# A change to a kernel

A Trainium2 kernel in Tile for eight cores. Each change is traced through the code before it is run; then its result is given, and at the end why.

## The inputs

From the reference program:

~~~python
kernel_name = 'mk_conv_preact_d2_conv_nchw32_ba6612'
_drawn_inputs = setup_float32
def setup_float32(seed: int = 0):
    np.random.seed(seed)
    _w = jnp.asarray
    def _rec_inputs():
        import jax
        import jax.numpy as jnp
        _gk = jax.random.key(0)
        x = -0.0001546 + 1 * jax.random.normal(jax.random.fold_in(_gk, 1), (8, 32, 512, 512), jnp.float32)
        return x
    x = _rec_inputs()
    def _L0_conv_setup():
        import jax, jax.numpy as jnp
        import numpy as np
        from jax import lax
        S_X = 0.05
        S_W = 0.01
        S_OUT = 0.1
        QMIN, QMAX = (-128.0, 127.0)
        N, C_IN, H, W = (16, 32, 512, 512)
        C_OUT, KH, KW = (32, 3, 3)
        def _quantize(v, scale):
            return jnp.clip(jnp.round(v / scale), QMIN, QMAX)
        key = jax.random.key(0)
        kx, kw, kb = jax.random.split(key, 3)
        x = jax.random.normal(kx, (N, C_IN, H, W), dtype=jnp.float32)
        weight = jax.random.normal(kw, (C_OUT, C_IN, KH, KW), dtype=jnp.float32) * 0.02
        bias = jax.random.normal(kb, (C_OUT,), dtype=jnp.float32) * 0.1
        return {'x': x, 'weight': weight, 'bias': bias}
    _L0_conv_all = _L0_conv_setup()
    _L0_conv_in = {k: v for k, v in _L0_conv_all.items() if k in ('weight', 'bias', )}
    del _L0_conv_all
    def _L1_conv_setup():
        import jax, jax.numpy as jnp
        import numpy as np
        K = 5
        def _adaptive_pool_matrix(size: int, k: int) -> jnp.ndarray:
            P = np.zeros((k, size), np.float32)
            for i in range(k):
                s = i * size // k
                e = -(-(i + 1) * size // k)
                P[i, s:e] = 1.0 / (e - s)
            return jnp.asarray(P)
        key = jax.random.key(0)
        k1, k2, k3 = jax.random.split(key, 3)
        B, Cin, Cout, H, W = (8, 32, 32, 256, 256)
        x = jax.random.normal(k1, (B, Cin, H, W), jnp.float32)
        conv_w = jax.random.normal(k2, (Cout, Cin), jnp.float32) * (1.0 / np.sqrt(Cin))
        conv_b = jax.random.normal(k3, (Cout,), jnp.float32) * 0.01
        return {'x': x, 'conv_w': conv_w, 'conv_b': conv_b}
    _L1_conv_all = _L1_conv_setup()
    _L1_conv_in = {k: v for k, v in _L1_conv_all.items() if k in ('conv_w', 'conv_b', )}
    del _L1_conv_all
    return {
        "x": x,
        "L0_conv_weight": _L0_conv_in["weight"],
        "L0_conv_bias": _L0_conv_in["bias"],
        "L1_conv_conv_w": _L1_conv_in["conv_w"],
        "L1_conv_conv_b": _L1_conv_in["conv_b"],
    }
def setup_float32(seed=0):
    import zlib
    import numpy as np
    out = dict(_drawn_inputs(seed))
    spreads = {}
    factors = {}
    for name, (base, spread) in spreads.items():
        noise = np.random.default_rng([zlib.crc32(name.encode()), seed]).standard_normal(out[name].shape)
        drawn = base * np.exp(spread * noise) if base else spread * noise
        out[name] = jnp.asarray(drawn.astype(out[name].dtype))
    for name, factor in factors.items():
        out[name] = (out[name] * factor).astype(out[name].dtype)
    return out
def setup_inputs():
    return {k: jnp.asarray(v).astype(jnp.bfloat16) for k, v in setup_float32(0).items()}
~~~

## The kernel

This version passes the check below.

~~~python
import contextlib
import numpy as np
import ml_dtypes
import concourse.bass as bass
from concourse import mybir
from concourse.libnrt import PhysicalAddress, get_dma_mask_from_physical
A = mybir.AluOpType
AF = mybir.ActivationFunctionType
BF = mybir.dt.bfloat16
F32 = mybir.dt.float32
F16 = mybir.dt.float16
POOL = mybir.EngineType.Pool
SP = mybir.EngineType.SP
PE = mybir.EngineType.PE
ACT = mybir.EngineType.Activation
DVE = mybir.EngineType.DVE
AX = mybir.AxisListType.X
NS = 8
NR = 8
W = 512
RPC = 64
NJ = 17
OFS = 1536.0
XB = 4
RING = 12
NLAND = 3
LAG = 0
OB = 6
def input_shard_spec():
    return {}
def _win(k):
    return k * 512 // 5, -(-(k + 1) * 512 // 5)
def _rank_windows(rank):
    ws = [k for k in range(5) if _win(k)[0] < (rank + 1) * RPC and _win(k)[1] > rank * RPC]
    assert 1 <= len(ws) <= 2
    return ws
OVS = [((b * 512 // 5) % RPC + 2) // 4 for b in range(1, 5)]
def _constants():
    p = np.arange(128)
    r, c = p // 32, p % 32
    h, R, c8 = p // 64, (p % 64) // 8, p % 8
    k = {}
    k["dl"] = (c[:, None] == c[None, :]).astype(np.float32)
    cs = (c[:, None] == np.arange(32)[None, :]).astype(np.float32)
    k["cs"] = np.stack([cs, cs * (r >= 2)[:, None], cs * (r < 2)[:, None]], 1).astype(ml_dtypes.bfloat16)
    k["dg"] = (c[:, None] // 2 == c[None, :] // 2).astype(np.float32)
    sel = np.zeros((32, 4, 128), np.float32)
    for g in range(4):
        sel[g * 8 + c8, g, p] = 1
    k["sel"] = sel
    rw = np.zeros((NR, 128, NJ, 64), np.float32)
    ov = np.zeros((NR, 128, 4, 32), np.float32)
    map2 = np.zeros((NR, 12, 27), np.float32)
    hw2 = 1.0 / (2 * 512 * 512)
    for rank in range(NR):
        ws = _rank_windows(rank)
        for j in range(NJ):
            for rr in range(4):
                row = 4 * j - 2 + rr
                if not 0 <= row < RPC:
                    continue
                g = rank * RPC + row
                for ch in range(32):
                    for gi, kw in enumerate(ws):
                        if _win(kw)[0] <= g < _win(kw)[1]:
                            rw[rank, rr * 32 + ch, j, gi * 32 + ch] = 1
                    if sum(_win(kw)[0] <= g < _win(kw)[1] for kw in ws) == 2:
                        ov[rank, rr * 32 + ch, OVS.index(j), ch] = 1
        for gi, kh in enumerate(ws):
            for kw in range(5):
                area = (_win(kh)[1] - _win(kh)[0]) * (_win(kw)[1] - _win(kw)[0])
                map2[rank, gi * 5 + kw, (4 - kh) * 5 + kw] = 1.0 / area
        map2[rank, 10, 25] = hw2
        map2[rank, 11, 26] = hw2
    k["rw"] = np.concatenate([rw.reshape(NR, 128, -1), ov.reshape(NR, 128, -1)], 2).astype(ml_dtypes.bfloat16)
    k["map2"] = map2.reshape(NR * 12, 27)
    map1 = np.zeros((NR, 2, 2), np.float32)
    map1[:, 0, 0] = hw2
    map1[:, 1, 1] = hw2
    map1 = map1.reshape(NR * 2, 2)
    k["map1"] = map1
    mk = np.ones((NR, 128, 8), np.float32)
    mk[0, :64, 1] = 0
    mk[7, 64:, 2] = 0
    mk[0, :, 3] = 0
    mk[7, :, 4] = 0
    mk[0, (R < 2) & (h == 0), 5] = 0
    mk[7, (R >= 6) & (h == 1), 6] = 0
    k["mk"] = mk
    slo = np.zeros((128, 32, 4), np.float32)
    shi = np.zeros((128, 32, 4), np.float32)
    for pp in range(128):
        if r[pp] >= 2:
            slo[pp, c[pp], r[pp] - 2] = 1
        else:
            shi[pp, c[pp], r[pp] + 2] = 1
    k["slh"] = np.stack([slo.reshape(128, 128), shi.reshape(128, 128)], 1).astype(ml_dtypes.bfloat16)
    m8 = np.zeros((128, 8, 4), np.float32)
    rm = np.zeros((128, 2, 128), np.float32)
    for pp in range(128):
        for ro in range(4):
            if 0 <= R[pp] - ro < 5:
                m8[pp, c8[pp], ro] = 1
        for u in range(2):
            rm[:, u, pp] = (r + 4 * u == R[pp])
    k["m8"] = m8.astype(ml_dtypes.bfloat16)
    k["rm"] = rm.astype(ml_dtypes.bfloat16)
    wm = np.zeros((128, 2, 5), np.float32)
    wm[r % 2 == 0, 0] = 1
    wm[r % 2 == 1, 1] = 1
    k["wm"] = wm
    return k
def kernel(tc, ins, outs):
    nc = tc.nc
    x, out = ins["x"], outs[0]
    V, S, T, G = nc.vector, nc.scalar, nc.tensor, nc.gpsimd
    pid = nc.sync.partition_id()
    pida = nc.scalar.partition_id()
    pidg = nc.gpsimd.partition_id()
    groups = [list(range(8))]
    kc = {n: nc.inline_tensor(np.ascontiguousarray(a), name="c_" + n) for n, a in _constants().items()}
    with (
        tc.sbuf_pool(name="const", bufs=1) as cp,
        tc.sbuf_pool(name="xp", bufs=XB) as xp_,
        tc.sbuf_pool(name="work", bufs=2) as wk,
        tc.sbuf_pool(name="small", bufs=2) as sm,
        tc.psum_pool(name="psc", bufs=4) as psc,
        tc.psum_pool(name="pso", bufs=1) as pso,
        tc.psum_pool(name="psw", bufs=1) as psw,
        tc.psum_pool(name="pss", bufs=1) as pss,
        contextlib.ExitStack() as late,
    ):
        setup = contextlib.ExitStack()
        tp = setup.enter_context(tc.sbuf_pool(name="setup", bufs=1))
        st = {}
        def base_of(eng):
            return {id(nc.sync): pid, id(nc.scalar): pida, id(nc.gpsimd): pidg}[id(eng)] * RPC
        def load_x(n, parts, engs, rows=range(4)):
            if n not in st:
                st[n] = dict(xt=xp_.tile([128, NJ + 2, W], BF, name="xt"))
            xt = st[n]["xt"]
            step = 16 // parts
            for a in range(0, 16, step):
                for r in rows:
                    eng = engs[r % len(engs)]
                    own = x[n, :, bass.ds(base_of(eng), RPC), :].rearrange("c (j r) w -> r c j w", r=4)
                    j0 = (1 if r >= 2 else 2) + a
                    eng.dma_start(out=xt[32 * r:32 * r + 32, j0:j0 + step, :], in_=own[(r + 2) % 4][:, a:a + step, :])
            if 3 not in rows:
                return
            eng = engs[-1]
            base = base_of(eng)
            htop = ((base + 508) & 511).with_bounds(min_val=0, max_val=508)
            hbot = ((base + 64) & 511).with_bounds(min_val=0, max_val=508)
            top = x[n, :, bass.ds(htop, 4), :].rearrange("c r w -> r c w")
            bot = x[n, :, bass.ds(hbot, 4), :].rearrange("c r w -> r c w")
            eng.dma_start(out=xt[64:128, 0, :], in_=top[0:2])
            eng.dma_start(out=xt[0:64, 1, :], in_=top[2:4])
            eng.dma_start(out=xt[64:128, NJ, :], in_=bot[0:2])
            eng.dma_start(out=xt[0:64, NJ + 1, :], in_=bot[2:4])
        warm = cp.tile([1, 1], F32, name="warm")
        V.memset(warm[:], 1.0)
        S.activation(warm[:], warm[:], AF.Sqrt)
        load_x(0, 2, [nc.scalar, nc.sync])
        load_x(1, 2, [nc.sync])
        def cload(name, shape, dt, src=None, pool=cp):
            t = pool.tile(shape, dt, name="k_" + name)
            nc.gpsimd.dma_start(out=t[:], in_=kc[name][:] if src is None else src)
            return t
        w0b = tp.tile([32, 32, 9], BF, name="w0b")
        nc.gpsimd.dma_start(out=w0b[:], in_=ins["L0_conv_weight"][:].rearrange("o i a b -> o i (a b)"))
        cs = cload("cs", [128, 3, 32], BF)
        dl = cload("dl", [128, 128], F32)
        w1b = tp.tile([32, 32], BF, name="w1b")
        nc.gpsimd.dma_start(out=w1b[:], in_=ins["L1_conv_conv_w"][:])
        b01 = tp.tile([32, 2], BF, name="b01")
        nc.gpsimd.dma_start(out=b01[:, 0:1], in_=ins["L0_conv_bias"][:].rearrange("(o a) -> o a", a=1))
        nc.gpsimd.dma_start(out=b01[:, 1:2], in_=ins["L1_conv_conv_b"][:].rearrange("(o a) -> o a", a=1))
        dg = cload("dg", [128, 128], F32)
        map1 = cload("map1", [16, 2], F32)
        sel = cload("sel", [32, 4, 128], F32, None, tp)
        rm = cload("rm", [128, 2, 128], BF, None, tp)
        mk = cload("mk", [128, 8], F32, kc["mk"][bass.ds(pidg, 1), :, :].rearrange("a p f -> (a p) f"))
        map2 = cload("map2", [96, 27], F32)
        m8 = cload("m8", [128, 8, 4], BF)
        wm = cload("wm", [128, 2, 5], F32)
        slh = cload("slh", [128, 2, 128], BF)
        rw = cload("rw", [128, NJ * 64 + 128], BF, kc["rw"][bass.ds(pidg, 1), :, :].rearrange("a p m -> (a p) m"))
        wlo = cp.tile([128, 3, 32], F16, name="wlo")
        whi = cp.tile([128, 3, 32], F16, name="whi")
        bias2 = cp.tile([128, 1], F32, name="bias2")
        wfb = cp.tile([128, 4, 4, 8], F32, name="wfb")
        wtab = cp.tile([32, 4, 128], BF, name="wtab")
        wtr = cp.tile([128, 2, 4, 128], BF, name="wtr")
        X2 = [cp.tile([128, 40], BF, name=f"X{i}") for i in range(2)]
        bv = cp.tile([128, 4], F32, name="bv")
        def setup_l0(between):
            wq = tp.tile([32, 288], F32, name="wq")
            MG = 12582912.0
            V.tensor_scalar(wq[:], w0b[:].rearrange("o i t -> o (i t)"), 100.0, MG, A.mult, A.add)
            V.tensor_scalar(wq[:], wq[:], MG, -128.0, A.subtract, A.max)
            V.tensor_scalar(wq[:], wq[:], 127.0, None, A.min)
            sb3 = tp.tile([32, 3], F32, name="sb3")
            V.tensor_reduce(sb3[:, 0:1], wq[:], AX, A.add)
            V.tensor_copy(sb3[:, 1:3], b01[:])
            wq4 = tp.tile([32, 9, 4, 32], F32, name="wq4")
            for r in range(4):
                V.tensor_copy(wq4[:, :, r, :], wq[:].rearrange("o (i t) -> o t i", t=9))
            between()
            psx = psc.tile([128, 512], F32, name="pC")
            for t in range(9):
                T.matmul(psx[:, t * 32:(t + 1) * 32], wq4[:, t, :, :].rearrange("o r i -> o (r i)"), dl[0:32, 0:32], start=True, stop=True)
            for kh in range(3):
                V.tensor_copy(wlo[32 * kh:32 * kh + 32, :, :], psx[32 * kh:32 * kh + 32, kh * 96:kh * 96 + 96].rearrange("p (k o) -> p k o", k=3))
                V.tensor_copy(whi[32 * kh + 32:32 * kh + 64, :, :], psx[32 * kh + 32:32 * kh + 64, kh * 96:kh * 96 + 96].rearrange("p (k o) -> p k o", k=3))
            psx = psc.tile([128, 512], F32, name="pC")
            T.matmul(psx[:, 0:2], dl[0:32, :], sb3[:, 0:2], start=True, stop=True)
            btmp = tp.tile([128, 1], F32, name="btmp")
            V.tensor_scalar(btmp[:], psx[:, 0:1], -0.005 * OFS, OFS, A.mult, A.add)
            V.scalar_tensor_tensor(bias2[:], psx[:, 1:2], 10.0, btmp[:], A.mult, A.add)
            return sb3
        w1f4 = tp.tile([32, 4, 32], F32, name="w1f4")
        def setup_l1a():
            for r in range(4):
                V.tensor_copy(w1f4[:, r, :], w1b[:])
            psx = psc.tile([128, 512], F32, name="pC")
            T.matmul(psx[:, 0:32], w1f4[:].rearrange("o r i -> o (r i)"), dl[0:32, 0:32], start=True, stop=True)
            psy = psc.tile([128, 512], F32, name="pC")
            T.matmul(psy[:], w1f4[:].rearrange("o r i -> o (r i)"), sel[:].rearrange("o a p -> o (a p)"), start=True, stop=True)
            V.memset(wfb[:], 0.0)
            for t in X2:
                V.memset(t[:], 0.0)
            return psx, psy
        def setup_l1b(sb3, psx, psy):
            for r in range(4):
                V.tensor_copy(wfb[32 * r:32 * r + 32, :, r, :], psx[32 * r:32 * r + 32, 0:32].rearrange("p (g c) -> p g c", g=4))
            V.tensor_copy(wtab[:].rearrange("i a p -> i (a p)"), psy[0:32, :])
            for u in range(2):
                V.tensor_tensor(wtr[:, u, :, :], psy[:].rearrange("i (a p) -> i a p", a=4), rm[:, u, :].unsqueeze(1).to_broadcast([128, 4, 128]), A.mult)
            ps = pss.tile([128, 512], F32, name="pS")
            for g in range(4):
                T.matmul(ps[:, g:g + 1], sel[:, g, :], sb3[:, 2:3], start=True, stop=True)
            V.tensor_copy(bv[:], ps[:, 0:4])
        V.memset(wlo[:], 0.0)
        V.memset(whi[:], 0.0)
        Lt = cp.tile([128, RING, 516], F16, name="Lt")
        Qt = cp.tile([128, RING, 516], F16, name="Qt")
        for t in (Lt, Qt):
            G.memset(t[:, :, 0:1], OFS)
            G.memset(t[:, :, 513:514], OFS)
        NF = 8
        Ft = [cp.tile([128, 516], BF, name=f"F{i}") for i in range(NF)]
        for t in Ft:
            G.memset(t[:, 0:2], 0.0)
            G.memset(t[:, 514:516], 0.0)
        sxw = cp.tile([128, 12], F32, name="sxw")
        sxt = cp.tile([128, 12], F32, name="sxt")
        G.memset(sxw[:], 0.0)
        G.memset(sxt[:], 0.0)
        sqs = cp.tile([128, 6], F32, name="sqs")
        junk = cp.tile([128, 4, W], BF, name="junk")
        CH = [(1, 3), (3, 7), (7, 11), (11, 15), (15, 16)]
        SG = [0, 5, 9, 13, 17, 19]
        VB = 5
        def square(xt, dst, c0, c):
            if c < 0:
                S.activation(junk[64:128, 0, :], xt[64:128, 1, :], AF.Square, accum_out=dst[64:128, c0:c0 + 1])
                S.activation(junk[0:64, 0, :], xt[0:64, NJ, :], AF.Square, accum_out=dst[0:64, c0:c0 + 1])
            else:
                a, b = CH[c]
                S.activation(junk[:, 0:b - a, :], xt[:, a + 1:b + 1, :], AF.Square, accum_out=dst[:, c0 + 1 + c:c0 + 2 + c])
        gate = cp.tile([128, 1], F32, name="gate")
        ev1 = cp.tile([16, 128], F32, name="ev1")
        ev2 = cp.tile([96, 128], F32, name="ev2")
        def gather(key, ev, pay):
            with tc.collective(replica_groups=groups, shared_outs=[ev[:]], sems=3, stream="ag" + key) as cc:
                inc = cc.remote_dma_broadcast_einops(ev[:], pay, remote_sem=cc.sems[0], repeat="R p f -> S (R p) f")
                cc.wait_inc(cc.sems[0], inc, acquire=[ev[:]])
        def new_s8(n):
            d = st[n]
            if "s8" not in d:
                d["s8"] = sm.tile([128, 12], F32, name="s8")
                V.memset(d["s8"][:, 0:6], 0.0)
        def total_half(n, k):
            xt = st[n]["xt"]
            new_s8(n)
            pT = psc.tile([128, 512], F32, name="pC")
            jobs = [(0, j + 1) for j in (range(1, 9) if k == 0 else range(9, 16))]
            total_mm(xt, pT, jobs if k == 0 else jobs + [(1, 1), (2, NJ)], True, True)
            V.tensor_reduce(st[n]["s8"][:, k:k + 1], pT[:], AX, A.add)
        def total_mm(xt, pT, jobs, first, last):
            for z, (u, j) in enumerate(jobs):
                T.matmul(pT[32 * (z % 4):32 * (z % 4) + 32, :], cs[:, u, :], xt[:, j, :],
                         start=first and z < 4, stop=last and z >= len(jobs) - 4, tile_position=(0, 32 * (z % 4)))
        def total_pe(n, c):
            d = st[n]
            xt = d["xt"]
            if "pT" not in d:
                d["pT"] = pso.tile([128, 512], F32, name=f"pO{n % 2}")
                new_s8(n)
            jobs = {1: [(0, j + 1) for j in range(1, 9)], 4: [(0, j + 1) for j in range(9, 16)] + [(1, 1), (2, NJ)]}
            if c in jobs:
                total_mm(xt, d["pT"], jobs[c] if c == 1 else jobs[4], c == 1, c == 4)
        def stats1_sq(n, c, dv=False):
            d = st[n]
            xt = d["xt"]
            if dv:
                a, b = CH[c]
                xs = xt[:, a + 1:b + 1, :]
                junkv = wk.tile([128, VB, W], BF, name="v")
                V.scalar_tensor_tensor(junkv[:, 0:b - a, :], xs, 1.0, xs, A.mult, A.mult, accum_out=d["s8"][:, 7 + c:8 + c])
            else:
                square(xt, d["s8"], 6, c)
        def stats1_send(n):
            d = st[n]
            s8 = d["s8"]
            if "pT" in d:
                V.tensor_reduce(s8[:, 0:1], d["pT"][:], AX, A.add)
            s2 = sm.tile([128, 2], F32, name="s2")
            V.tensor_reduce(s2[:], s8[:].rearrange("p (a b) -> p a b", a=2), AX, A.add)
            ps = pss.tile([128, 512], F32, name="pS")
            T.matmul(ps[0:2, 0:128], s2[:], dg[:], start=True, stop=True)
            pay = sm.tile([2, 128], F32, name="pay1")
            V.tensor_copy(pay[:], ps[0:2, 0:128])
            gather("1", ev1, pay[:])
        def stats1_var(n):
            ps = pss.tile([128, 512], F32, name="pS")
            T.matmul(ps[:, 0:2], ev1[:], map1[:], start=True, stop=True)
            q = st[n]["q"] = sm.tile([128, 16], F32, name="q1")
            variance(ps, 0, q, 1e-5)
        def stats1_recv(n):
            q = st[n]["q"]
            V.reciprocal(q[:, 1:2], q[:, 1:2])
            V.tensor_scalar(q[:, 2:3], q[:, 1:2], 20.0, None, A.mult)
            V.tensor_scalar(q[:, 3:4], q[:, 0:1], q[:, 2:3], None, A.mult)
            V.tensor_scalar(q[:, 4:9], mk[:, 0:5], q[:, 2:3], None, A.mult)
            V.tensor_scalar(q[:, 9:14], mk[:, 0:5], q[:, 3:4], OFS, A.mult, A.subtract)
        def root(q):
            S.activation(q[:, 1:2], q[:, 1:2], AF.Sqrt)
        def variance(ps, c, q, eps):
            V.tensor_copy(q[:, 0:2], ps[:, c:c + 2])
            V.scalar_tensor_tensor(q[:, 1:2], q[:, 0:1], q[:, 0:1], q[:, 1:2], A.mult, A.subtract)
            V.tensor_scalar(q[:, 1:2], q[:, 1:2], -1.0, eps, A.mult, A.add)
        def quant(n, c, move=False):
            d = st[n]
            xt, q = d["xt"], d["q"]
            a, b = SG[c], SG[c + 1]
            def clip(dst, s0, s1, o, p0, p1, q0, q1):
                while s0 < s1:
                    t = (s0 - o) % RING
                    e = min(s0 + 4, s1, s0 + RING - t)
                    V.tensor_scalar(dst[q0:q1, t:t + e - s0, 1:513], v[p0:p1, s0 - a:e - a, :], OFS - 128.0, OFS + 127.0, A.max, A.min)
                    s0 = e
            v = wk.tile([128, VB, W], F16, name="v")
            for s0, s1, k, p0, p1 in ((0, 1, 3, 64, 128), (1, 2, 1, 0, 128), (2, 17, 0, 0, 128), (17, 18, 2, 0, 128), (18, 19, 4, 0, 64)):
                lo, hi = max(s0, a), min(s1, b)
                if lo < hi:
                    V.tensor_scalar(v[p0:p1, lo - a:hi - a, :], xt[p0:p1, lo:hi, :], q[p0:p1, 4 + k:5 + k], q[p0:p1, 9 + k:10 + k], A.mult, A.subtract)
            clip(Lt, max(1, a), min(18, b), 1, 0, 128, 0, 128)
            if move:
                lo, hi = max(1, a), min(18, b)
                while lo < hi:
                    tl, th = (lo - 1) % RING, lo % RING
                    e = min(hi, lo + RING - tl, lo + RING - th)
                    nc.sync.dma_start(out=Qt[0:64, th:th + e - lo, 1:513], in_=Lt[64:128, tl:tl + e - lo, 1:513])
                    nc.sync.dma_start(out=Qt[64:128, tl:tl + e - lo, 1:513], in_=Lt[0:64, tl:tl + e - lo, 1:513])
                    lo = e
                if b > 18:
                    clip(Qt, 18, b, 1, 0, 64, 64, 128)
                return
            clip(Qt, a, min(18, b), 0, 64, 128, 0, 64)
            clip(Qt, max(1, a), b, 1, 0, 64, 64, 128)
        def blocks(c):
            return (SG[c] - 2 if c else 0), SG[c + 1] - 2
        def conv(n, j):
            d = st[n]
            c = [c for c in range(5) if blocks(c)[0] <= j < blocks(c)[1]][0]
            if ("v2", c) not in d:
                d["v2", c] = wk.tile([128, 4, W], F16, name="v2")
            ps = psc.tile([128, 512], F32, name="pC")
            for kx in range(3):
                f = dict(start=kx == 0, stop=kx == 2)
                T.matmul(ps[0:32, :], whi[:, kx, :], Qt[:, j % RING, kx:kx + 512], tile_position=(0, 0), **f)
                T.matmul(ps[32:64, :], wlo[:, kx, :], Lt[:, j % RING, kx:kx + 512], tile_position=(0, 32), **f)
                T.matmul(ps[64:96, :], whi[:, kx, :], Lt[:, j % RING, kx:kx + 512], tile_position=(0, 64), **f)
                T.matmul(ps[96:128, :], wlo[:, kx, :], Qt[:, (j + 1) % RING, kx:kx + 512], tile_position=(0, 96), **f)
            S.activation(d["v2", c][:, j - blocks(c)[0], :], ps[:], AF.Identity, bias=bias2[:], scale=0.005)
        def addx(n, c):
            d = st[n]
            xt = d["xt"]
            j0, j1 = blocks(c)
            vv = d["v2", c][:, 0:j1 - j0, :]
            V.tensor_scalar(vv, vv, OFS - 128.0, OFS + 127.0, A.max, A.min)
            V.tensor_scalar(vv, vv, OFS, 0.1, A.subtract, A.mult)
            xs = xt[:, j0 + 1:j1 + 1, :]
            V.tensor_tensor(xs, xs, vv, A.add)
            if j0 == 0:
                V.tensor_scalar(xt[:, 1, :], xt[:, 1, :], mk[:, 1:2], None, A.mult)
            if j1 == NJ:
                V.tensor_scalar(xt[:, NJ, :], xt[:, NJ, :], mk[:, 2:3], None, A.mult)
        def stats2_part(n, c):
            d = st[n]
            xt = d["xt"]
            if c == 0:
                d["pW"] = psw.tile([128, 512], F32, name="pW")
            for j in range(*blocks(c)):
                o = 64 * (j % 2)
                T.matmul(d["pW"][o:o + 64, :], rw[:, 64 * j:64 * j + 64], xt[:, j + 1, :], start=j < 2, stop=j >= NJ - 2, tile_position=(0, o))
            square(xt, sqs, 0, c)
            if c == 4:
                square(xt, sqs, 0, -1)
        def stats2_sum(n):
            d = st[n]
            psW, xt = d["pW"], d["xt"]
            pv = psc.tile([128, 512], F32, name="pC")
            for k, j in enumerate(OVS):
                T.matmul(pv[32 * k:32 * k + 32, :], rw[:, NJ * 64 + 32 * k:NJ * 64 + 32 * k + 32], xt[:, j + 1, :], start=True, stop=True, tile_position=(0, 32 * k))
            tw = sm.tile([128, 5], F32, name="tw")
            def wv(off, n_, ln):
                a = psW[:, off:off + ln]
                return bass.AP(a.tensor, a.offset, [list(a.ap[0]), [102, n_], [1, ln]])
            V.tensor_reduce(tw[:, 0:2], wv(0, 2, 103), AX, A.add)
            V.tensor_reduce(tw[:, 2:3], wv(204, 1, 104), AX, A.add)
            V.tensor_reduce(tw[:, 3:5], wv(307, 2, 103), AX, A.add)
            tot = sm.tile([128, 2], F32, name="tot")
            V.tensor_reduce(tot[:, 0:1], psW[:], AX, A.add)
            V.tensor_reduce(tot[:, 1:2], pv[:], AX, A.add)
            V.tensor_tensor(sxt[:, 10:11], tot[:, 0:1], tot[:, 1:2], A.subtract)
            for gi in range(2):
                V.tensor_tensor(sxw[:, 5 * gi:5 * gi + 5], tw[:], wm[:, gi, :], A.mult)
            V.tensor_reduce(sxt[:, 11:12], sqs[:], AX, A.add)
        def stats2_send(n):
            ps = pss.tile([128, 512], F32, name="pS")
            T.matmul(ps[0:12, 0:128], sxw[:], dl[:], start=True, stop=False)
            T.matmul(ps[0:12, 0:128], sxt[:], dg[:], start=False, stop=True)
            pay = sm.tile([12, 128], F32, name="pay2")
            V.tensor_copy(pay[:], ps[0:12, 0:128])
            gather("2", ev2, pay[:])
        def stats2_var(n):
            d = st[n]
            ps = d["ps2"] = pss.tile([128, 512], F32, name="pS")
            T.matmul(ps[:, 0:27], ev2[:], map2[:], start=True, stop=True)
            q = d["q2"] = sm.tile([128, 4], F32, name="q2")
            variance(ps, 25, q, 1e-5)
        def stats2_recv(n):
            d = st[n]
            ps, q = d["ps2"], d["q2"]
            V.reciprocal(q[:, 1:2], q[:, 1:2])
            X = X2[n % 2]
            xb = sm.tile([32, 1], F32, name="xb")
            xb2 = sm.tile([32, 2], BF, name="xb2")
            for r in range(4):
                b0, b1 = 32 * r, 32 * r + 32
                V.tensor_scalar(X[b0:b1, 5 * r:5 * r + 25], ps[b0:b1, 0:25], q[b0:b1, 0:1], q[b0:b1, 1:2], A.subtract, A.mult)
            V.tensor_scalar(xb[:], q[0:32, 0:1], q[0:32, 1:2], -1.0, A.mult, A.mult)
            V.tensor_copy(xb2[:, 0:1], xb[:])
            V.tensor_tensor(xb2[:, 1:2], xb[:], xb2[:, 0:1], A.subtract)
            wf = sm.tile([128, 128], BF, name="wf")
            V.tensor_scalar(wf[:], wfb[:].rearrange("p g r c -> p (g r c)"), q[:, 1:2], None, A.mult)
            d["X"], d["xb"], d["wf"] = X, xb2, wf
        def stats2_filters(n):
            d = st[n]
            X, xb = d["X"], d["xb"]
            ps = pss.tile([128, 512], F32, name="pS")
            for g in range(4):
                for k in range(2):
                    T.matmul(ps[:, 128 + g:129 + g], wtab[:, g, :], xb[:, k:k + 1], start=k == 0, stop=k == 1)
            for g in range(4):
                T.matmul(ps[:, g * 32:g * 32 + 20], wtr[:, 0, g, :], X[:, 20:40], start=True, stop=False)
                T.matmul(ps[:, g * 32:g * 32 + 20], wtr[:, 1, g, :], X[:, 0:20], start=False, stop=True)
            tt = sm.tile([128, 4, 20], BF, name="tt")
            fb = sm.tile([128, 4, 3], F32, name="fb")
            V.tensor_tensor(fb[:, :, 1], ps[:, 128:132], bv[:], A.add)
            V.tensor_scalar(fb[:, :, 0], fb[:, :, 1], mk[:, 5:6], None, A.mult)
            V.tensor_scalar(fb[:, :, 2], fb[:, :, 1], mk[:, 6:7], None, A.mult)
            V.tensor_tensor(tt[:], ps[:, 0:128].rearrange("p (g f) -> p g f", g=4)[:, :, 0:20], bv[:].unsqueeze(2).to_broadcast([128, 4, 20]), A.add)
            wd = sm.tile([128, 4, 5, 32], BF, name="wd")
            for g in range(4):
                V.tensor_tensor(
                    wd[:, g, :, :].rearrange("p x (c r) -> p x c r", c=8),
                    m8[:].unsqueeze(1).to_broadcast([128, 5, 8, 4]),
                    tt[:, g, :].rearrange("p (r x) -> p x r", r=4).unsqueeze(2).to_broadcast([128, 5, 8, 4]),
                    A.mult)
            d.update(fb=fb, wd=wd)
        fcnt = [0]
        def conv1(n, i, mid):
            d = st[n]
            xt, wf, fb, wd = d["xt"], d["wf"], d["fb"], d["wd"]
            kv = 0 if i == 0 else 2 if i == 7 else 1
            F = []
            po = []
            def residual(t):
                for g in range(4):
                    for h in range(2):
                        u = t ^ h
                        k0 = 64 * (1 - u)
                        T.matmul(po[h][32 * g:32 * g + 32, :], slh[k0:k0 + 64, u, 32 * g:32 * g + 32], xt[k0:k0 + 64, i + 8 * h + 1 + u, :],
                                 start=t == 0, stop=t == 1, tile_position=(k0, 32 * g))
            for g in range(4):
                if g == 2:
                    po += [pso.tile([128, 512], F32, name=f"pO{h}") for h in range(2)]
                    residual(0)
                ps = psc.tile([128, 512], F32, name="pC")
                for h in range(2):
                    for u in range(2):
                        pp = 64 * h + 32 * u
                        T.matmul(ps[pp:pp + 32, :], wf[:, 32 * g:32 * g + 32], xt[:, i + 8 * h + 1 + u, :], start=True, stop=True, tile_position=(0, pp))
                f = Ft[fcnt[0] % NF]
                fcnt[0] += 1
                S.activation(f[:, 2:514], ps[:], AF.Identity, bias=fb[:, g, kv:kv + 1], scale=1.0)
                F.append(f)
                if g in mid:
                    mid[g]()
            for dx in range(5):
                for g in (2, 3, 0, 1):
                    for h in range(2):
                        T.matmul(po[h][32 * g:32 * g + 32, :], wd[64 * h:64 * h + 64, g, dx, :], F[g][64 * h:64 * h + 64, dx:dx + 512],
                                 start=False, stop=False, tile_position=(64 * h, 32 * g))
            residual(1)
            return po
        def finish_pair(n, i, po):
            o = op_.tile([128, 2, W], BF, name="o")
            for h in range(2):
                V.tensor_copy(o[:, h, :], po[h][:])
            pend.append((n, i, o))
        scnt = [0]
        def send():
            n, i, o = pend.pop(0)
            land = lp.tile([128, 7, 2, W], BF, name="land")
            stream = f"out{scnt[0] % NLAND}"
            scnt[0] += 1
            k = scnt[0]
            with tc.collective(replica_groups=groups, shared_outs=[land[:]], sems=2, stream=stream, alternate_barrier_sems=True) as cc:
                for arm in tc.SwitchCoreId([POOL], n=128):
                    rk = arm.logical % 8
                    here = int(arm) % 128
                    chip = here // 8 * 8
                    if rk == 0:
                        cc.wait_entry_barrier(synchronizes=[land[:]])
                        cc.wait_inc(cc.sems[1], 16 * (NR - 1), acquire=[land[:]])
                    else:
                        [dst] = [chip + j for j in range(8)
                                 if PhysicalAddress.from_phys(chip + j, node_id=arm.node_id_4).to_logical() == arm.logical - rk]
                        pa = PhysicalAddress.from_phys(dst, node_id=arm.node_id_4)
                        mask = get_dma_mask_from_physical(here, dst)
                        parts = 16 // bin(mask).count("1")
                        for a in range(0, 2, 2 // parts):
                            e = a + 2 // parts
                            cc.remote_dma(land[:, rk - 1, a:e, :], o[:, a:e, :], remote_sem=cc.sems[1], pid=pa.pnc, routing_id=pa.rid,
                                          dma_engine_mask=mask, local_sem=cc.sems[0])
                        cc.wait_inc(cc.sems[0], 16, acquire_for_writing=[o[:]], block_collective=k > 8 * NS - 8)
            with tc.If(pid == 0):
                for h in range(2):
                    r0 = 4 * i + 32 * h
                    nc.sync.dma_start(out=out[n, :, r0:r0 + 4, :].rearrange("c r w -> c (r w)"), in_=o[:, h, :])
                dv = out[n].rearrange("c (m i r) w -> i r c m w", i=8, r=4)
                for r in range(4):
                    nc.sync.dma_start(out=dv[i, r, :, 2:2 * NR, :], in_=land[r::4, :, :, :].rearrange("c k b w -> c (k b) w"))
        pend = []
        with tc.manual_schedule(engines={PE, ACT, DVE, POOL, SP}):
            def first():
                for c in range(5):
                    total_pe(0, c)
                for c in (1, 2, 4, -1):
                    stats1_sq(0, c)
                for c in (0, 3):
                    stats1_sq(0, c, True)
                stats1_send(0)
            sb3 = setup_l0(first)
            psxy = setup_l1a()
            new_s8(1)
            for c in (0, 1, 2, 3, 4, -1):
                stats1_sq(1, c)
            stats1_var(0)
            root(st[0]["q"])
            stats1_recv(0)
            nc.sync.dma_start(out=gate[:], in_=st[0]["q"][:, 0:1])
            load_x(2, 1, [nc.sync])
            quant(0, 0)
            quant(0, 1)
            setup_l1b(sb3, *psxy)
            setup.close()
            lp = late.enter_context(tc.sbuf_pool(name="land", bufs=NLAND))
            op_ = late.enter_context(tc.sbuf_pool(name="ob", bufs=OB))
            for c in range(5):
                for j in range(*blocks(c)):
                    conv(0, j)
                if c + 2 < 5:
                    quant(0, c + 2, True)
                addx(0, c)
                if c:
                    stats2_part(0, c - 1)
                if c == 0:
                    for k in range(5):
                        total_pe(1, k)
                    stats1_send(1)
                if c == 3:
                    stats1_var(1)
                if c == 4:
                    root(st[1]["q"])
            load_x(3, 1, [nc.sync])
            stats2_part(0, 4)
            stats2_sum(0)
            stats1_recv(1)
            stats2_send(0)
            new_s8(2)
            quant(1, 0)
            for c in (-1, 0, 1):
                stats1_sq(2, c)
            total_half(2, 0)
            for j in range(3):
                conv(1, j)
            quant(1, 1)
            stats2_var(0)
            root(st[0]["q2"])
            stats2_recv(0)
            stats2_filters(0)
            for j in range(3, 5):
                conv(1, j)
            addx(1, 0)
            total_half(2, 1)
            quant(1, 2)
            for n in range(NS):
                m, p, e = n + 1, n + 2, n + 3
                A0, C0, D0 = m < NS, p < NS, e < NS
                KM = {0: [5, 6], 1: [7, 8, 9], 2: [10, 11, 12, 13], 3: [14, 15, 16]}
                KP = {6: [0, 1], 7: [2, 3, 4]}
                QM = {1: 3, 2: 4}
                AM = {2: [1], 3: [2], 4: [4]}
                for i in range(8):
                    after = [(m, 0)] if A0 and i == 0 else []
                    if A0:
                        for c in AM.get(i, []):
                            addx(m, c)
                            after.append((m, c))
                        if i in QM:
                            quant(m, QM[i])
                    if C0:
                        if i == 6:
                            quant(p, 1)
                    ks = [(m, k) for k in KM.get(i, [])] if A0 else []
                    ks += [(p, k) for k in KP.get(i, [])] if C0 else []
                    def mid1(i=i, ks=ks):
                        for k in ks[:1] if len(ks) > 1 else []:
                            conv(*k)
                        if A0 and i == 5:
                            stats2_send(m)
                        if C0 and i == 5:
                            quant(p, 0)
                        if C0 and i == 4:
                            stats1_var(p)
                    def mid3(i=i, ks=ks):
                        for k in ks[1:] or ks:
                            conv(*k)
                        if D0 and i in (5, 6):
                            total_half(e, i - 5)
                        if C0 and i == 4:
                            root(st[p]["q"])
                        if A0 and i == 6:
                            stats2_var(m)
                        if A0 and i == 7:
                            stats2_filters(m)
                        if C0 and i == 2:
                            stats1_send(p)
                    po = conv1(n, i, {1: mid1, 3: mid3})
                    if A0 and i == 3:
                        late3 = [(m, 3)]
                    elif A0 and i == 4:
                        after = late3 + after
                    for a in after:
                        stats2_part(*a)
                    if A0 and i == 3:
                        addx(m, 3)
                    finish_pair(n, i, po)
                    if C0 and i == 7:
                        addx(p, 0)
                    if A0 and i == 4:
                        stats2_sum(m)
                    if C0 and i == 4:
                        stats1_recv(p)
                    if D0 and i in (5, 6, 7):
                        new_s8(e)
                        for c in {5: [-1, 0], 6: [1], 7: [2]}[i]:
                            stats1_sq(e, c)
                    if A0 and i == 6:
                        root(st[m]["q2"])
                        stats2_recv(m)
                    if D0 and n and i < 2:
                        load_x(e, 1, [nc.sync], [2 * i, 2 * i + 1])
                    if C0:
                        if i in (0, 1):
                            stats1_sq(p, 3 + i, i == 0)
                        if n == 0 and i == 0:
                            stats1_sq(p, 2)
                    while len(pend) > LAG:
                        send()
                if C0:
                    quant(p, 2)
            while pend:
                send()
~~~

## The check

Each version is built for the chip and then run in the instruction-level simulator with its race detector on. The run must end, and the outputs must be finite and agree with the reference within bounds. A version can fail by a data race, a semaphore race, a deadlock, NaN or inf, wrong values, a read of memory that it has not written, or a refusal by the build. The simulator fills memory that was never written with NaN and refuses most reads of bytes that still belong to an earlier tile. Tile gives a tile its slot at its first write; tiles of one tag take their slots in the order in which the code first writes them, while other ready work may be reordered; a deadlock over slots is found when the kernel is built.

## Change 1, to the kernel above

~~~diff
--- before.py
+++ after.py
@@ -23,9 +23,9 @@
 OFS = 1536.0
 XB = 4
 RING = 12
-NLAND = 3
+NLAND = 4
 LAG = 0
-OB = 6
+OB = 4
 def input_shard_spec():
     return {}
 def _win(k):
~~~

### Trace

1. Hunk, line one: `NLAND = 3` becomes 4. It sets `bufs=NLAND` of pool "land" and the modulus in `stream = f"out{scnt[0] % NLAND}"`. Line two: `OB = 6` becomes 4, the `bufs` of pool "ob". Tags touched: "land", "o". PSUM, shapes and indices elsewhere are untouched.

2. Sizes. `land = lp.tile([128, 7, 2, W], BF)` is 7·2·512·2 = 14336 B per partition. `o = op_.tile([128, 2, W], BF)` is 2·512·2 = 2048 B. Land goes 43008 to 57344, ob goes 12288 to 8192. Net growth is 10240 B, so the whole SBUF has to be summed.

3. Pool "const", bufs 1, each tile rounded up to 32 B: warm 32, cs 192, dl 512, dg 512, map1 32, mk 32, map2 128, m8 64, wm 64, slh 512, rw (1088+128)·2 = 2432, wlo 192, whi 192, bias2 32, wfb 512, wtab 1024, wtr 2048, X0 and X1 192, bv 32. That makes 8736. Lt and Qt are 12·516·2 = 12384 each, giving 33504. Eight F tiles of 1032, rounded to 1056, add 8448, giving 41952. sxw, sxt, sqs add 160; junk 4096; gate 32; ev1 and ev2 1024. Total 47264 B.

4. Pool "xp": `[128, NJ + 2, W]` is 19·512·2 = 19456, times XB = 4, so 77824. Pool "work", bufs 2: v is 5·512·2 = 5120 (the `junkv` tile carries the same name and size), v2 is 4096, so 18432. Pool "small", bufs 2: s8 64, s2 32, pay1 512, q1 64, pay2 512, q2 32, tw 32, tot 32, xb 32, xb2 32, wf 256, tt 160, fb 64, wd 1280 = 3104, so 6208.

5. Is the setup pool still held when land and ob open? `setup.close()` stands just before `lp = late.enter_context(...)`, so its roughly 9.5 KB (wq4 4608, sel 2048, wq 1152 and the rest) is handed back and may be reused. It does not count. All the other pools sit in the outer `with` and remain open to the end.

6. Sum without land and ob: 47264 + 77824 + 18432 + 6208 = 149728. Before the change: 149728 + 43008 + 12288 = 205024. After: 149728 + 57344 + 8192 = 215264. The Trainium skill's SBUF page gives 224 KiB per partition with 16 KiB set aside for DMA descriptors: 229376 − 16384 = 212992. The old total leaves 7968 B free; the new one is 2272 B over.

7. Does rounding create the overrun? Dropping all 32 B padding saves 192 for the F tiles, 32 for the X tiles, and about 24 B or less for each of some twenty small tiles, the small pool's twice over. That stays well below 1 KiB, so an unpadded total still exceeds 212992. The reuse of the setup bytes was already granted in full. The overrun remains, and Tile has no spill: the pool cannot be placed.

8. Rotation of land, supposing it fitted. `scnt` starts at 0: sends 1 to 5 use out0, out1, out2, out3, out0, and land slots 0, 1, 2, 3, 0. Stream and slot keep the same period of 4, so a stream always meets its own slot. The collective's `shared_outs=[land[:]]` orders the reuse against the earlier reading stores. Two `sems` per collective plus the alternating barrier semaphores for one more stream are small against the 256 on the core, of which some are reserved; how the builder shares them is not printed.

9. Does OB = 4 deadlock? With `LAG = 0`, `while len(pend) > LAG: send()` empties `pend` in the same trip as `finish_pair`, so at the first write of o number 5 the sends of o 1 to 4 are already traced. Each sender ends with `cc.wait_inc(cc.sems[0], 16, acquire_for_writing=[o[:]], ...)`, which orders the later `V.tensor_copy` into that slot behind the transfer; rank 0's stores from `o` are ordinary traced DMA reads. In a middle trip, send 33, the same holds; for 57 to 64 only `block_collective` turns true. Nothing waits on a later tile, so the smaller ring costs overlap only.

10. Weighing: the rotation and the smaller ring close by the matching period and the `acquire_for_writing` wait. The space sum does not close: 215264 B per partition against 212992 B. Allocation precedes any simulated instruction, so this would be met first, on every schedule. The forecast is a refusal by the build for lack of SBUF; the remaining doubt is whether the builder's limit is exactly 208 KiB.

Verdict before the run: the build refuses it (chance of passing: 10 in 100).

### Result

The version was refused by the build.

~~~text
ValueError: Not enough space for pool "ob" with 8 kb per partition, max_allocated=0 in MemoryType.SB. There was 5.625 kb per partition left
Pool allocated at kernel.py:584
~~~

## Trying a fix

Step 6 found this fault: land at `NLAND = 4` takes 57344 B and "ob" at `OB = 4` takes 8192 B. The message's 8 kb is that "ob" request and 5.625 kb (5760 B) is what remains, so 2432 B are missing. Cutting `NF` to 5 frees 3168 B and keeps both changed lines.

~~~diff
--- before.py
+++ after.py
@@ -249,5 +249,5 @@
             G.memset(t[:, :, 0:1], OFS)
             G.memset(t[:, :, 513:514], OFS)
-        NF = 8
+        NF = 5
         Ft = [cp.tile([128, 516], BF, name=f"F{i}") for i in range(NF)]
         for t in Ft:
~~~

Three F tiles fewer give back 3 x 1056 = 3168 B, so 8928 B are free for the 8192 B of "ob", leaving 736 B. Each `conv1` holds four F tiles until its `dx` matmuls; five suffice, and a reused tile waits only for matmuls earlier in the order. The remaining risk lies in the fourth output stream's semaphores and in sends never yet simulated with rings of four, both unlikely to fail. Chance of passing: 86 in 100.

The patched version passed the check.

The run confirms that the freed 3168 B hold "ob" and that rings of four for land and o complete the check; it was not run on a chip. It does not show the 736 B margin, which is arithmetic. The patch cures the shortage and keeps both changed lines. It gives up three F tiles, but no overlap that the printed order allows: the matmuls filling `ps` for the next `conv1` already follow the previous one's `dx` matmuls in the PE queue.

## Why change 1 failed

The deciding rule is the message's: a pool must fit in what the open pools leave. The size, about 208 KiB usable per partition, comes from the SBUF page of the Trainium skill. Pool "land" is entered just before "ob" and takes its space first. In the first kernel three land tiles left 20096 B, and six o tiles needed 12288 B; that slack of 7808 B was the protection, and the change's 10240 B of growth exceeds it.

On a chip. The build refuses this version, so no program exists and nothing reaches a chip.

The trace in hindsight. Step 6 decided it, on the sums of steps 2 to 4, which recount correctly. Its "2272 B over" is 160 B too small against the message's shortage, and the printed lines do not show where the other 160 B go. Its "7968 B free" for the old version is too large by the same 160 B: 20096 − 12288 = 7808 B. In step 7 "about 24 B or less for each" is false: `warm`, `bias2`, `gate`, `xb` and `xb2` hold 4 B and pad by 28 B. Total padding recounts to 760 B, so its bound of 1 KiB holds.

The first result confirms step 10's forecast of a refusal, but not that the limit is exactly 208 KiB: the unexplained 160 B may be a lower limit or space that the printed lines do not show. Steps 8 and 9, on rotation and the smaller ring, were first exercised in the patched version, whose pass agrees with both: four streams and four o tiles brought no deadlock and no race. Step 8 left the sharing of semaphores to unprinted builder code; the run shows only that the fourth stream was accepted.

To carry over. When a change alters the `bufs` or the tiles of an SBUF pool, work out each pool whose `bufs` holds for all its tags and whose tiles have no `offset`, as here, as its `bufs` times the sum over its tags of the largest tile's bytes per partition, each rounded up to 32 B, and add up every pool that is open together, at each point where a pool is entered, against about 208 KiB.
